# A change to a kernel

A Trainium2 kernel in Tile for eight cores. Each change is traced through the code before it is run; then its result is given, and at the end why.

## The inputs

From the reference program:

~~~python
kernel_name = 'mk_macaron_d2_jaxref_r8_182807'
~~~

The reference program's inputs, by name, type and shape, before any split over the cores:

~~~text
L0_attn_x: bfloat16 [8, 512, 128]
L0_attn_w_in: bfloat16 [128, 512]
L0_attn_conv_w: bfloat16 [256, 1, 4]
L0_attn_conv_b: bfloat16 [256]
L0_attn_w_B: bfloat16 [256, 16]
L0_attn_w_C: bfloat16 [16, 256]
L0_attn_w_out: bfloat16 [256, 128]
L0_ffn_W1: bfloat16 [8, 128, 512]
L0_ffn_b1: bfloat16 [8, 512]
L0_ffn_W2: bfloat16 [8, 512, 128]
L0_ffn_b2: bfloat16 [8, 128]
L0_ffn_gate_W: bfloat16 [128, 8]
L0_ffn_shared_W: bfloat16 [128, 128]
L0_ffn_shared_b: bfloat16 [128]
L0_ffn_gamma: bfloat16 [128]
L0_ffn_beta: bfloat16 [128]
L1_attn_w_attn: bfloat16 [128, 2056]
L1_attn_w_proj: bfloat16 [1024, 128]
L1_attn_ln_w: bfloat16 [64]
L1_ffn_router_w: bfloat16 [8, 128]
L1_ffn_w1: bfloat16 [8, 128, 512]
L1_ffn_b1: bfloat16 [8, 512]
L1_ffn_w2: bfloat16 [8, 512, 128]
L1_ffn_b2: bfloat16 [8, 128]
~~~

## The kernel

This version passes the check below. Parts that the changes do not touch are left out, as marked.

~~~python
import numpy as np
import ml_dtypes
import concourse.bass as bass
import concourse.tile as tile
from concourse import mybir
ACT = mybir.ActivationFunctionType
ALU = mybir.AluOpType
AX = mybir.AxisListType
DT = mybir.dt
BF = DT.bfloat16
FH = DT.float16
F32 = DT.float32
GROUP = [list(range(8))]
CAP = 768.0
BIAS = {
    "A50": -2, "A51": 10, "F10": 290, "F11": 289, "F30": 148, "F31": 220, "F40": 197, "F41": 207, "F60":
    244, "F61": 120, "G50": -53, "G51": 106, "H50": 41, "H51": -63, "P10": -11, "P11": -229, "P30":
    -175, "P31": -119, "P50": 166, "P51": -96, "S20": -133, "S21": 50, "X10": -28, "X11": -176, "X30":
    -25, "X31": -153, "X40": 114, "X41": -188, "X60": -167, "X61": 78, "out": -182, "w": -28, "warm":
    3000, "wl": -298,
}
HEAD_STEP = 1500
TABLE_PENALTY = 44000
def input_shard_spec():
    return {"L0_attn_x": (("core_a", "core_b", "hbm"), None, None)}
def _consts():
    i = np.arange(128)
    ident = np.eye(128)
    tri = (i[:, None] <= i[None, :]).astype(np.float64)
    low = (i[:, None] > i[None, :]).astype(np.float64)
    cen = ident - 1.0 / 128
    neg = np.where(i[:, None] > i[None, :], -1e30, 0.0)
    ones = np.ones((128, 128))
    dup = (i[:, None] % 64 == i[None, :] % 64).astype(np.float64)
    T = 512
    div = 2.0 * np.pi / float(T) ** (np.arange(0, 64, 2, dtype=np.float32) / 64)
    ang = np.arange(T, dtype=np.float32)[:, None] * np.asarray(div, dtype=np.float32)[None, :]
    cos = np.repeat(np.cos(ang), 2, axis=-1).T
    sin = np.repeat(np.sin(ang), 2, axis=-1).T
    tab = np.concatenate([cos, sin], 0)
    bmat = np.concatenate([ident, tri, low, neg, ones, cen, dup, ident / 128, ones / 128, tri - ident], 1).astype(ml_dtypes.bfloat16)
    hmat = np.concatenate([ident] + [tab], 1).astype(np.float16)
    pm = np.zeros((8, 8), np.float32)
    for r in range(8):
        pm[r, :r] = 1.0
    fmat = np.concatenate([ident, np.tile(np.arange(8), (128, 1))], 1).astype(np.float32)
    return bmat, hmat, pm, fmat
class Lazy:
    __slots__ = ("t", "chain", "shape", "count")
    def __init__(self, t, chain, shape, count):
        self.t, self.chain, self.shape, self.count = t, chain, shape, count
    def __getitem__(self, idx):
        shape, count = None, None
        if self.shape is not None:
            ix = idx if isinstance(idx, tuple) else (idx,)
            shape = []
            for d, i in enumerate(ix):
                if isinstance(i, slice):
                    a, b, st = i.indices(self.shape[d])
                    shape.append((b - a + st - 1) // st)
            shape += list(self.shape[len(ix):])
            count = int(np.prod(shape))
        return Lazy(self.t, self.chain + (("__getitem__", (idx,), {}),), shape, count)
    def rearrange(self, *a, **k):
        return Lazy(self.t, self.chain + (("rearrange", a, k),), None, self.count)
    def unsqueeze(self, d):
        sh = None if self.shape is None else list(self.shape[:d]) + [1] + list(self.shape[d:])
        return Lazy(self.t, self.chain + (("unsqueeze", (d,), {}),), sh, self.count)
    def to_broadcast(self, sh):
        return Lazy(self.t, self.chain + (("to_broadcast", (sh,), {}),), list(sh), int(np.prod(sh)))
    def real(self):
        x = self.t.get()
        for name, a, k in self.chain:
            x = getattr(x, name)(*a, **k)
        return x
class LTile(Lazy):
    __slots__ = ("pool", "dt", "name", "tag", "bufs", "obj", "left", "writers", "readers", "psum")
    def __init__(self, pool, shape, dt, name, tag, bufs, psum):
        super().__init__(self, (), list(shape), int(np.prod(shape)))
        self.pool, self.dt, self.name, self.tag, self.bufs, self.psum = pool, dt, name, tag, bufs, psum
        self.obj, self.left, self.writers, self.readers = None, 0, [], []
    def get(self):
        if self.obj is None:
            kw = {} if self.tag is None else {"tag": self.tag, "bufs": self.bufs}
            self.obj = self.pool.tile(self.shape, self.dt, name=self.name, **kw)
        return self.obj
class Op:
    __slots__ = ("eng", "fn", "cost", "deps", "succ", "tiles", "rank", "idx", "ndep", "ready", "extra", "table", "bias", "ph", "step")
def _res(v):
    return v.real() if isinstance(v, Lazy) else v
class Recorder:
    def __init__(self, tc):
        self.tc, self.ops, self.tiles = tc, [], []
        self.loads, self.bytes, self.ph, self.step = 0, 0, "w", 0
    def tile(self, pool, shape, dt, name, tag=None, bufs=None, psum=False):
        t = LTile(pool, shape, dt, name, tag, bufs, psum)
        self.tiles.append(t)
        return t
    def add(self, eng, cost, fn, reads, writes, extra=0.0, table=None):
        op = Op()
        op.table, op.ph, op.step = table, self.ph, self.step
        op.eng, op.cost, op.fn, op.extra = eng, cost, fn, extra
        op.idx, op.deps, op.succ = len(self.ops), {}, []
        rt = {r.t for r in reads}
        wt = {w.t for w in writes}
        for t in rt:
            for w in t.writers:
                op.deps[w] = True
        for t in wt:
            for w in t.writers:
                if w.eng == eng:
                    op.deps.setdefault(w, False)
            for r in t.readers:
                if r is not op:
                    op.deps.setdefault(r, r.eng != eng)
        for t in rt:
            t.readers.append(op)
        for t in wt:
            t.writers.append(op)
        op.tiles = list(rt | wt)
        for t in op.tiles:
            t.left += 1
        self.ops.append(op)
        return op
    def emit(self):
        ops = self.ops
        for op in ops:
            for d in op.deps:
                d.succ.append(op)
        def lat(a, b, true):
            if a.eng == b.eng:
                return (127.0 if true and a.eng != "P" else 0.0) + a.extra
            return (190.0 if true else 100.0) + a.extra
        for op in reversed(ops):
            op.bias = 1000.0 * BIAS.get(op.ph, 0) - HEAD_STEP * op.step
            op.rank = 0.01 + op.cost + max((s.rank + lat(op, s, s.deps[op]) for s in op.succ), default=0.0)
        engs = ("P", "A", "V", "G", "D")
        free = {e: 0.0 for e in engs}
        avail = {e: [] for e in engs}
        used = {}
        frees = []
        for op in ops:
            op.ndep, op.ready = len(op.deps), 0.0
            if op.ndep == 0:
                avail[op.eng].append(op)
        order = []
        t = 0.0
        have = set()
        table = None
        while len(order) < len(ops):
            for f in [f for f in frees if f[0] <= t]:
                used[f[1]] -= 1
                frees.remove(f)
            progress = False
            for e in engs:
                if free[e] > t:
                    continue
                best, top = None, 0.0
                for op in avail[e]:
                    sw = op.table is not None and op.table != table
                    val = op.rank + op.bias - 0.05 * op.idx - (TABLE_PENALTY if sw else 0.0)
                    if op.ready > t or (best is not None and val <= top):
                        continue
                    need = {}
                    for x in op.tiles:
                        if x.tag is not None and x not in have:
                            need[x.tag] = need.get(x.tag, 0) + 1
                    lim = {x.tag: x.bufs for x in op.tiles if x.tag is not None}
                    if all(used.get(k, 0) + n <= lim[k] for k, n in need.items()):
                        best, top = op, val
                if best is None:
                    continue
                op = best
                avail[e].remove(op)
                order.append(op)
                end = t + op.cost
                if op.table is not None and op.table != table:
                    end += 1283.0
                    table = op.table
                free[e] = end
                for x in op.tiles:
                    if x.tag is not None and x not in have:
                        have.add(x)
                        used[x.tag] = used.get(x.tag, 0) + 1
                    x.left -= 1
                    if x.left == 0 and x.tag is not None:
                        frees.append((end + 100.0, x.tag))
                for s in op.succ:
                    s.ndep -= 1
                    s.ready = max(s.ready, end + lat(op, s, s.deps[op]))
                    if s.ndep == 0:
                        avail[s.eng].append(s)
                progress = True
            if progress:
                continue
            nxt = [free[e] for e in engs if free[e] > t]
            nxt += [o.ready for e in engs for o in avail[e] if o.ready > t]
            nxt += [f[0] for f in frees if f[0] > t]
            if not nxt:
                raise RuntimeError("schedule stuck %s %s" % (used, [(o.eng, o.idx, [(x.name, x.tag) for x in o.tiles if x not in have]) for e in engs for o in avail[e]][:30]))
            t = min(nxt)
        self.span = max(free.values())
        with self.tc.manual_schedule():
            for op in order:
                op.fn()
class Eng:
    def __init__(self, rec, key, eng):
        self._r, self._k, self._e = rec, key, eng
    def __getattr__(self, m):
        def call(*a, cost=None, after=(), **k):
            out = k["out"] if "out" in k else a[0]
            ins = [v for v in list(a[1:]) + [v for n, v in k.items() if n != "out"] if isinstance(v, Lazy)]
            outs = [out] if isinstance(out, Lazy) else []
            r = self._r
            if cost is None:
                cost = self.estimate(m, out, ins, k)
            ins = ins + list(after)
            extra = 0.0
            if m == "dma_start":
                extra = 2000.0
                if outs:
                    r.loads += 1
                    r.bytes += out.count * 2
                    extra += max(0.0, r.bytes / 360.0 - 379.0 * r.loads)
            fn = getattr(self._e, m)
            def go():
                fn(*[_res(v) for v in a], **{n: _res(v) for n, v in k.items()})
            table = None
            if m == "activation":
                f = a[2]
                table = 1 if f in (ACT.Gelu, ACT.Tanh) else 2 if f == ACT.Exp else 3 if f == ACT.Ln else None
            return r.add(self._k, cost, go, ins, outs, extra, table)
        return call
    def estimate(self, m, out, ins, k):
        if self._k == "D":
            return 400.0
        n = 768 if out.count is None else out.count // out.t.shape[0]
        if out.shape is not None:
            n = out.count // out.shape[0]
        ps = out.t.psum or any(i.t.psum for i in ins)
        wide = out.t.dt in (F32,) or any(i.t.dt in (F32,) and i.count and i.count > 4096 for i in ins)
        e = self._k
        if e == "P":
            slow = any(i.t.dt == F32 for i in ins)
            return max(n, 40) * (1.3 if slow else 0.545) + 3.0
        if e == "A":
            return 55.0 + n * 0.83 + (95.0 if any(i.t.dt == F32 and i.t.shape[-1] < 4 for i in ins) else 0.0)
        if e == "V":
            if m in ("bn_stats",):
# ... lines 250 to 255 left out
            if m == "tensor_tensor_scan":
                return 70.0 + 2.1 * n
            if m in ("scalar_tensor_tensor", "tensor_scalar") and n == 128:
                return 263.0
            if ps or wide:
# ... lines 261 to 264 left out
        if e == "G":
            if m == "memset":
                return 30.0 + 0.8 * n
            if m == "tensor_tensor" and n <= 2:
                return 664.0
            return 110.0 + n * (3.0 if m == "tensor_scalar" and wide else 2.1 if wide else 1.75)
        return 400.0
def kernel(tc, ins, outs):
    nc = tc.nc
    out = outs[0]
    with (
# ... lines 276 to 278 left out
        tc.psum_pool(name="pa", bufs=2) as pa,
        tc.psum_pool(name="pb", bufs=2) as pb,
        tc.psum_pool(name="pc", bufs=2) as pc,
    ):
        rec = Recorder(tc)
        V, S, P, G, D = (Eng(rec, k, e) for k, e in (("V", nc.vector), ("A", nc.scalar), ("P", nc.tensor),
                                                   ("G", nc.gpsimd), ("D", nc.sync)))
        class Pool:
            def __init__(self, pool, bufs, psum=False):
                self.pool, self.bufs, self.psum = pool, bufs, psum
            def tile(self, shape, dt, name, tag=None, bufs=None):
                if tag is None and self.bufs > 1:
                    tag = name
                return rec.tile(self.pool, shape, dt, name, tag, bufs or self.bufs, self.psum)
        cp, wp, xp = Pool(cp, 1), Pool(wp, 2), Pool(xp, 2)
        pa, pb, pc = Pool(pa, 2, True), Pool(pb, 2, True), Pool(pc, 2, True)
        bmat_np, hmat_np, pm_np, fmat_np = _consts()
        bmat_d = nc.inline_tensor(bmat_np, name="c_bmat")
# ... lines 297 to 300 left out
        x0 = [cp.tile([128, 2, 128], BF, name=f"x0_{hf}") for hf in range(2)]
        xv = ins["L0_attn_x"][0].rearrange("(f p c) d -> f p c d", p=128, c=2)
        D.dma_start(out=x0[0][:], in_=xv[0])
        bmat = cp.tile([128, 10 * 128], BF, name="bmat")
        D.dma_start(out=bmat[:], in_=bmat_d[:, :])
        hmat = cp.tile([128, 640], FH, name="hmat")
        D.dma_start(out=hmat[:], in_=hmat_d[:, :])
        fmat = cp.tile([128, 136], F32, name="fmat")
        D.dma_start(out=fmat[:], in_=fmat_d[:, :])
        identb, tri, low, neg, ones, cen, dup, ident128, ones128, trs = [
            bmat[:, i * 128:(i + 1) * 128] for i in range(10)]
        identh = hmat[:, 0:128]
# ... lines 313 to 315 left out
        def load(name, shape, ap, eng=None):
            t = cp.tile(shape, BF, name="w_" + name)
            (eng or D).dma_start(out=t[:], in_=ap)
            return t
        gW = load("gate", [128, 8], ins["L0_ffn_gate_W"][:, :])
        b1_0 = load("b1_0", [8, 512], ins["L0_ffn_b1"][:, :])
        W1_0, W1_1 = [], []
        W2_0 = cp.tile([128, 8, 4, 128], BF, name="W2_0")
        W2_1 = cp.tile([128, 8, 4, 128], BF, name="W2_1")
        def load_w(W1, W2, n1, n2, q):
            t = wp.tile([128, 2, 512], BF, name="W1r", tag="W1r", bufs=4)
            D.dma_start(out=t[:], in_=ins[n1][2 * q:2 * q + 2].rearrange("e p h -> p e h"))
            W1 += [t[:, 0, :], t[:, 1, :]]
            D.dma_start(out=W2[:, 2 * q:2 * q + 2],
                        in_=ins[n2][2 * q:2 * q + 2].rearrange("e (p j) d -> p e j d", j=4))
        load_w(W1_0, W2_0, "L0_ffn_W1", "L0_ffn_W2", 0)
        shW = load("shW", [128, 128], ins["L0_ffn_shared_W"][:, :])
        shb = load("shb", [1, 128], ins["L0_ffn_shared_b"][:].unsqueeze(0))
        b2_0 = load("b2_0", [8, 128], ins["L0_ffn_b2"][:, :])
        D.dma_start(out=x0[1][:], in_=xv[1])
        for q in range(1, 4):
            load_w(W1_0, W2_0, "L0_ffn_W1", "L0_ffn_W2", q)
        gam = load("gam", [128, 128], ins["L0_ffn_gamma"][:].unsqueeze(0).to_broadcast([128, 128]))
        bet = load("bet", [128, 128], ins["L0_ffn_beta"][:].unsqueeze(0).to_broadcast([128, 128]))
        w_in = load("w_in", [128, 512], ins["L0_attn_w_in"][:, :])
        cw = wp.tile([128, 2, 512], BF, name="W1r", tag="W1r", bufs=4)[:].rearrange("p a b -> p (a b)")
        D.dma_start(out=cw, in_=ins["L0_attn_conv_w"].rearrange("c o k -> o (c k)").to_broadcast([128, 1024]))
        cb = load("cb", [128, 2], ins["L0_attn_conv_b"][:].rearrange("(k p) -> p k", p=128))
        wB = load("wB", [128, 2, 16], ins["L0_attn_w_B"].rearrange("(k p) n -> p k n", p=128))
# ... lines 345 to 353 left out
        lnw = cp.tile([128, 1], BF, name="lnw")
        D.dma_start(out=lnw[0:64, :], in_=ins["L1_attn_ln_w"][:].unsqueeze(1))
        D.dma_start(out=lnw[64:128, :], in_=ins["L1_attn_ln_w"][:].unsqueeze(1))
        pmask = cp.tile([128, 8], F32, name="pmask")
        D.dma_start(out=pmask[:], in_=pm_d[bass.ds(pid, 1), :].to_broadcast([128, 8]))
        mhalf = cp.tile([128, 8], F32, name="mhalf")
        G.memset(mhalf[:], -0.5)
        onesb = cp.tile([128, 1], F32, name="onesb")
        G.memset(onesb[:], 1.0)
        dec = cp.tile([16, 256], F32, name="dec")
        G.memset(dec[:], 0.9)
        W1p_0 = [cp.tile([128, 4, 128], FH, name=f"W1p0_{e}") for e in range(8)]
        W1p_1 = [cp.tile([128, 4, 128], FH, name=f"W1p1_{e}") for e in range(8)]
        gsum0 = cp.tile([128, 8], F32, name="gsum0")
        gsum1 = cp.tile([128, 8], F32, name="gsum1")
        shWp = cp.tile([128, 128], FH, name="shWp")
        gam2 = cp.tile([128, 128], F32, name="gam2")
        bet2 = cp.tile([128, 128], F32, name="bet2")
        wk = cp.tile([128, 4, 256], FH, name="wk")
        cbf = cp.tile([128, 2], F32, name="cbf")
        cbh = cp.tile([128, 2], F32, name="cbh")
        rT = cp.tile([128, 8], BF, name="rT")
        wst = cp.tile([128, 24, 2, 64], BF, name="wst")
        wv = cp.tile([128, 8, 64], FH, name="wv")
        wvs = cp.tile([128, 8], F32, name="wvs")
        lnwf = cp.tile([128, 1], F32, name="lnwf")
        wpl = cp.tile([128, 8, 128], FH, name="wpl")
        vaug = [cp.tile([128, 2, 8, 65], FH, name=f"vaug{hf}") for hf in range(2)]
        kk = [[cp.tile([128, 2, 256], FH, name=f"kk{hf}{g}") for g in range(4)] for hf in range(2)]
        Wt = [cp.tile([128, 8, n], BF, name=f"Wt{hf}") for hf, n in ((0, 384), (1, 896))]
        ysb = [[cp.tile([128, 2, 4, 65], BF, name=f"ysb{hf}{g}") for g in range(4)] for hf in range(2)]
        def tile_c(w=512, dtype=F32):
            return pc.tile([128, w], dtype, name="ps_c", tag="c")
        def tile_b(w=512, dtype=F32):
            return pb.tile([128, w], dtype, name="ps_b", tag="b")
        def tile_a():
            return pa.tile([128, 1024], F32, name="ps_a", tag="a")
        def gather(dst, src, rd=None, rs=None):
            def go():
                d, m = dst.get(), src.get()
                dv = d[:].rearrange(rd) if rd else d[:]
                mv = m[:].rearrange(rs) if rs else m[:]
                with tc.collective(replica_groups=GROUP, shared_outs=[d[:]], sems=1) as cc:
                    (recv,) = cc.sems
                    cc.remote_dma_broadcast_einops(dv, mv, remote_sem=recv, repeat="R p f -> S p R f")
                    cc.wait_inc(recv, 16, acquire=[d[:]])
            rec.add("G", 900.0, go, [src], [dst], 2500.0)
        def colsum(dst, w):
            ps = tile_c()
            P.matmul(ps[:, 0:8], ones, w, start=True, stop=True)
            V.tensor_copy(dst, ps[:, 0:8])
        def prep_sh():
            ps = tile_c()
            P.matmul(ps[:, 0:128], cen, shW[:], start=True, stop=False)
            P.matmul(ps[:, 0:128], ones128[0:1, :], shb[:], start=False, stop=True)
            V.tensor_copy(shWp[:], ps[:, 0:128])
        def prep_w1(dst, W1, b1, e):
            ps = tile_b()
            P.matmul(ps[:], cen, W1[e], start=True, stop=False)
            P.matmul(ps[:], ident128[0:8, e:e + 1].to_broadcast([8, 128]), b1[:], start=False, stop=True)
            S.copy(dst[e][:], ps[:].rearrange("p (q j) -> p j q", j=4))
        def prep_ssm():
            for k in range(4):
                V.tensor_tensor(wk[:, k, :], w_in[:, 0:256], cw.rearrange("p (c k) -> p k c", k=4)[:, k, :], ALU.mult)
            V.tensor_copy(cbf[:], cb[:])
            V.tensor_scalar(cbh[:], cb[:], 0.5, None, ALU.mult)
        def prep_l1():
            ps = tile_c(1024, BF)
            P.transpose(ps[:, 0:8], rW[:], identb[0:8, 0:8])
            V.tensor_copy(rT[:], ps[:, 0:8])
            colsum(gsum1[:], rT[:])
        def prep_attn():
# ... lines 426 to 432 left out
            V.tensor_reduce(wvs[:], wvr, AX.X, ALU.add)
            V.scalar_tensor_tensor(wv[:], wvs[:].unsqueeze(2).to_broadcast([128, 8, 64]), -1.0 / 64, wvr,
                                   ALU.mult, ALU.add)
            V.tensor_copy(lnwf[:], lnw[:])
# ... lines 437 to 439 left out
        def stats(x, nm):
            st = wp.tile([128, 2, 6], F32, name="st", tag=f"st{nm}")
            mv = wp.tile([128, 2, 2], F32, name="mv", tag=f"mv{nm}")
            ve = wp.tile([128, 2], F32, name="ve", tag=f"ve{nm}")
            rs = wp.tile([128, 2], F32, name="rs", tag=f"rs{nm}")
            for c in range(2):
                V.bn_stats(st[:, c, :], x[:, c, :])
            for c in range(2):
                V.bn_aggr(mv[:, c, :], st[:, c, :])
            V.tensor_scalar(ve[:], mv[:, :, 1], 1e-5, None, ALU.add)
            G.tensor_tensor(rs[:], ve[:], mhalf[:, 0:2], ALU.pow)
            return mv, rs
        def ln_T(x, wide=False):
            mv, rs = stats(x, "n")
            xn = wp.tile([128, 2, 128], F32 if wide else FH, name="xn", tag="xnw" if wide else "xn")
            ps = tile_c(512, F32) if wide else tile_c(1024, FH)
            for c in range(2):
                V.tensor_scalar(xn[:, c, :], x[:, c, :], mv[:, c, 0:1], rs[:, c:c + 1], ALU.subtract, ALU.mult)
                P.transpose(ps[:, c * 128:(c + 1) * 128], xn[:, c, :], idf if wide else identh)
            return ps
        def front(x, w, gsum):
            psT = ln_T(x, True)
            hi = wp.tile([128, 256], FH, name="hi", tag="hi", bufs=4)
            S.activation(hi[:], psT[:, 0:256], ACT.Identity, bias=onesb[:, 0:1])
            lo = wp.tile([128, 256], FH, name="lo", tag="lo")
# ... lines 465 to 470 left out
            lg = wp.tile([128, 2, 8], F32, name="lg", tag="lg")
            V.tensor_tensor(lg[:], pl[:, 0:16].rearrange("p (c e) -> p c e", c=2),
                            gsum[:].unsqueeze(1).to_broadcast([128, 2, 8]), ALU.subtract)
            mx = wp.tile([128, 2, 8], F32, name="mx", tag="mx")
            ix = wp.tile([128, 2, 8], DT.uint32, name="ix", tag="ix")
            ixf = wp.tile([128, 2, 2], F32, name="ixf", tag="ixf")
# ... lines 477 to 481 left out
        def onehot(ixf, k, dtype, nm):
            oh = wp.tile([128, 2, 8], dtype, name="oh", tag="oh" + nm, bufs=4)
            V.tensor_tensor(oh[:], iota8.unsqueeze(1).to_broadcast([128, 2, 8]),
                            ixf[:, :, k:k + 1].to_broadcast([128, 2, 8]), ALU.is_equal)
            return oh
        def comb_b2(comb, b2):
            pt = tile_c()
            for c in range(2):
                P.transpose(pt[0:8, c * 128:(c + 1) * 128], comb[:, c, :], idf)
            cT = wp.tile([8, 256], FH, name="cT", tag="cT")
            V.tensor_copy(cT[:], pt[0:8, 0:256])
            p2 = tile_c()
            for c in range(2):
                sl = slice(c * 128, (c + 1) * 128)
                P.matmul(p2[:, sl], cT[:, sl], b2[:], start=True, stop=True)
            return p2[:, 0:256].rearrange("p (c d) -> p c d", c=2)
        def front0(x):
            hi, lg, mx, ixf = front(x, gW[:], gsum0)
            mid = wp.tile([128, 2], F32, name="mid", tag="mid")
            V.tensor_tensor(mid[:], mx[:, :, 0], mx[:, :, 1], ALU.add)
            dd = wp.tile([128, 2, 8], F32, name="dd", tag="dd")
            V.scalar_tensor_tensor(dd[:], mid[:].unsqueeze(2).to_broadcast([128, 2, 8]), -0.5, lg[:],
                                   ALU.mult, ALU.add)
            th = wp.tile([128, 2, 8], F32, name="th", tag="th")
# ... lines 506 to 508 left out
            sel = wp.tile([128, 2, 8], F32, name="sel", tag="sel")
            V.scalar_tensor_tensor(sel[:], oh[:], 1.0, oh2[:], ALU.mult, ALU.add)
            V.scalar_tensor_tensor(th[:], th[:], 1.0, sel[:], ALU.add, ALU.mult)
            comb = wp.tile([128, 2, 8], F32, name="comb", tag="comb", bufs=4)
# ... lines 513 to 516 left out
            sh = wp.tile([128, 2, 128], F32, name="sh", tag="sh")
            S.activation(sh[:].rearrange("p c d -> p (c d)"), psh[:, 0:256], ACT.Gelu)
            p2 = comb_b2(comb, b2_0)
            acc = wp.tile([128, 2, 128], F32, name="acc", tag="acc", bufs=3)
            V.scalar_tensor_tensor(acc[:], sh[:], 0.5, p2, ALU.mult, ALU.add)
            return hi, comb, acc
        def experts(hi, comb, acc, W1p, W2, prep=None):
            hts = {}
            def mm1(e):
                if prep:
                    prep(e)
                ht = wp.tile([128, 4, 256], FH, name="ht", tag="ht", bufs=5)
                ps = tile_a()
                for j in range(4):
                    P.matmul(ps[:, j * 256:(j + 1) * 256], W1p[e][:, j, :], hi[:], start=True, stop=True)
                S.activation(ht[:].rearrange("p j t -> p (j t)"), ps[:], ACT.Gelu)
                hts[e] = ht
# ... lines 534 to 557 left out
        def post0(x, acc):
            xb = wp.tile([128, 2, 128], F32, name="xb", tag="xb")
            G.tensor_tensor(xb[:], x[:], bet2[:].unsqueeze(1).to_broadcast([128, 2, 128]), ALU.add)
            mv, rs = stats(acc, "o")
            t = wp.tile([128, 2, 128], F32, name="t", tag="t")
            xn = xp.tile([128, 2, 128], F32, name="xnew", tag="x", bufs=5)
            for c in range(2):
                V.scalar_tensor_tensor(t[:, c, :], acc[:, c, :], mv[:, c, 0:1], gam2[:], ALU.subtract, ALU.mult)
                V.scalar_tensor_tensor(xn[:, c, :], t[:, c, :], rs[:, c:c + 1], xb[:, c, :], ALU.mult, ALU.add)
            return xn
        prev = {}
        def ssm(hf, x):
            psT = ln_T(x)
            xt = wp.tile([128, 259], FH, name="xt", tag="xt")
# ... lines 572 to 584 left out
            th = wp.tile([128, 4, 256], FH, name="thx", tag="thx")
# ... lines 586 to 589 left out
            xz = wp.tile([128, 4, 256], FH, name="xz", tag="xz")
# ... lines 591 to 596 left out
            h = wp.tile([16, 256], FH, name="h", tag="h")
# ... lines 598 to 604 left out
            yy = wp.tile([128, 2, 256], FH, name="yy", tag="yy")
# ... lines 606 to 612 left out
            xn = xp.tile([128, 2, 128], F32, name="xnew", tag="x", bufs=5)
            V.tensor_tensor(xn[:], po[:, 0:256].rearrange("p (c d) -> p c d", c=2), x[:], ALU.add)
            return xn
        def front1(x):
            hi, lg, mx, ixf = front(x, rT[:], gsum1)
            oh = onehot(ixf, 0, BF, "b")
            dd = wp.tile([128, 2, 8], F32, name="dd", tag="dd")
            V.tensor_tensor(dd[:], lg[:], mx[:, :, 0:1].to_broadcast([128, 2, 8]), ALU.subtract)
            th = wp.tile([128, 2, 8], F32, name="th", tag="th")
            S.activation(th[:], dd[:], ACT.Tanh, scale=0.5)
            dn = wp.tile([128, 2, 8], F32, name="dn", tag="dn")
            V.tensor_scalar(dn[:], th[:], -1.0, 1.0, ALU.mult, ALU.add)
            rd = wp.tile([128, 2, 8], F32, name="rd", tag="rd")
            V.reciprocal(rd[:], dn[:])
            V.scalar_tensor_tensor(th[:], th[:], 1.0, rd[:], ALU.add, ALU.mult)
            sm = wp.tile([128, 2], F32, name="sm", tag="sm")
            V.tensor_reduce(sm[:], th[:], AX.X, ALU.add)
            pr = wp.tile([128, 2], F32, name="pr", tag="pr")
            V.reciprocal(pr[:], sm[:])
            comb = wp.tile([128, 2, 8], F32, name="comb", tag="comb", bufs=4)
            V.scalar_tensor_tensor(comb[:], pr[:].unsqueeze(2).to_broadcast([128, 2, 8]), 0.5, oh[:],
                                   ALU.mult, ALU.mult)
            p2 = comb_b2(comb, b2_1)
            acc = wp.tile([128, 2, 128], F32, name="acc", tag="acc", bufs=3)
            V.tensor_copy(acc[:], p2)
            return hi, comb, acc, oh
        def exchange(ohs, nm):
            pcn = tile_c()
            seq = [oh[:, c, :] for oh in ohs for c in range(2)]
            for i, o in enumerate(seq):
                P.matmul(pcn[:, 32:40], ones, o, start=(i == 0), stop=(i == 3), after=seq)
            mine = wp.tile([128, 8], F32, name="mine", tag="mine")
            V.tensor_copy(mine[:], pcn[:, 32:40])
            every = wp.tile([128, 8, 8], F32, name="every", tag="every" + nm, bufs=1)
            gather(every, mine)
            pcm = tile_c()
            for c in range(4):
                o = pcm[:, c * 8:c * 8 + 8]
                h0 = c - c % 2
                for c2 in range(h0):
                    P.matmul(o, ones, seq[c2], start=(c2 == 0), stop=False, after=seq)
                P.matmul(o, tri, seq[h0], start=(h0 == 0), stop=False, after=seq)
                P.matmul(o, tri if c % 2 else trs, seq[h0 + 1], start=False, stop=True)
            om = wp.tile([128, 8, 8], F32, name="om", tag="om")
            V.tensor_tensor(om[:], every[:].rearrange("p r e -> p e r"),
                            pmask[:].unsqueeze(1).to_broadcast([128, 8, 8]), ALU.mult)
            off = wp.tile([128, 8], F32, name="off", tag="off")
            V.tensor_reduce(off[:], om[:], AX.X, ALU.add)
            pos = wp.tile([128, 4, 8], F32, name="pos", tag="pos")
            V.tensor_tensor(pos[:], pcm[:, 0:32].rearrange("p (c e) -> p c e", c=4),
                            off[:].unsqueeze(1).to_broadcast([128, 4, 8]), ALU.add)
            for hf in range(2):
                V.tensor_tensor(pos[:, 2 * hf:2 * hf + 2, :], pos[:, 2 * hf:2 * hf + 2, :], ohs[hf][:], ALU.mult)
            kept = wp.tile([128, 4], F32, name="kept", tag="kept")
# ... lines 667 to 669 left out
        def post1(hf, x, acc, kept, last=False):
            xn = xp.tile([128, 2, 128], BF if last else F32, name="xnew", tag="xf" if last else "x",
                         bufs=2 if last else 5)
            for c in range(2):
                V.scalar_tensor_tensor(xn[:, c, :], acc[:, c, :], kept[:, 2 * hf + c:2 * hf + c + 1], x[:, c, :],
                                       ALU.mult, ALU.add)
            return xn
        gates, ngates = {}, {}
        aTs = [[], []]
        NS = (384, 896)
        def att_pre(hf, x):
            psT = ln_T(x)
            xt = wp.tile([128, 256], FH, name="hi", tag="hi", bufs=4)
# ... lines 683 to 686 left out
            z = wp.tile([128, 16], F32, name="z", tag="z")
            V.tensor_scalar(z[:], pg[:, 0:16], 6.906768, None, ALU.add)
            za = wp.tile([128, 16], F32, name="za", tag="za")
            V.scalar_tensor_tensor(za[:], z[:], -1.0, z[:], ALU.mult, ALU.max)
            ze = wp.tile([128, 16], F32, name="ze", tag="ze")
            S.activation(ze[:], za[:], ACT.Exp, scale=-1.0)
            zl = wp.tile([128, 16], F32, name="zl", tag="zl")
            S.activation(zl[:], ze[:], ACT.Ln, bias=onesb[:, 0:1])
            lg = wp.tile([128, 2, 8], FH, name="lga", tag="lga")
            V.scalar_tensor_tensor(lg[:].rearrange("p c h -> p (c h)"), z[:], 0.0, zl[:], ALU.min, ALU.subtract)
            nlg = wp.tile([128, 2, 8], FH, name="nlg", tag="nlg")
# ... lines 698 to 703 left out
            for q, (j, i) in enumerate(prs):
                o = pB[:, q * 8:q * 8 + 8]
                P.matmul(o, low, gates[j], start=True, stop=(i == j + 1))
                for m in range(j + 1, i):
                    P.matmul(o, ones, gates[m], start=False, stop=(m == i - 1))
            Bp = wp.tile([128, 5, 8], F32, name="Bp", tag="Bp")
            S.activation(Bp[:, 0:len(prs), :].rearrange("p q h -> p (q h)"), pB[:, 0:8 * len(prs)], ACT.Exp)
            off = {}
            n = 0
# ... lines 713 to 717 left out
            for i in (2 * hf, 2 * hf + 1):
                o = off[(i, i)]
                pd = tile_a()
                for g in range(2):
                    for h in range(4):
                        P.matmul(pd[:, g * 512 + h * 128:g * 512 + (h + 1) * 128],
                                 gates[i][:, g * 4 + h:g * 4 + h + 1].to_broadcast([128, 128]), tri,
                                 start=(h == 0), stop=False)
                    P.matmul(pd[:, g * 512:(g + 1) * 512], tri,
                             ngates[i][:, g * 4:g * 4 + 4].unsqueeze(2).to_broadcast([128, 4, 128]),
                             start=False, stop=False)
                    P.matmul(pd[:, g * 512:(g + 1) * 512], identb, neg.unsqueeze(1).to_broadcast([128, 4, 128]),
                             start=False, stop=True)
                S.activation(Wt[hf][:, :, o:o + 128], pd[:].rearrange("p (h t) -> p h t", h=8), ACT.Exp)
                if i > 0:
                    pe = tile_a()
                    for h in range(8):
                        P.matmul(pe[:, h * 128:(h + 1) * 128], gates[i][:, h:h + 1].to_broadcast([128, 128]), tri,
                                 start=True, stop=True)
                    E = wp.tile([128, 8, 128], BF, name="E", tag="E", bufs=2)
                    S.activation(E[:].rearrange("p h t -> p (h t)"), pe[:], ACT.Exp)
                    for q, (j, i2) in enumerate(prs):
                        if i2 == i:
                            oo = off[(j, i)]
                            if j == 1:
                                for h in range(8):
                                    S.activation(Wt[hf][:, h, oo:oo + 128], E[:, h, :], ACT.Copy,
                                                 scale=Bp[:, q, h:h + 1], cost=293.0)
                                continue
                            eng = V if hf == 0 else G
                            eng.tensor_tensor(Wt[hf][:, :, oo:oo + 128], E[:],
                                              Bp[:, q, :].unsqueeze(2).to_broadcast([128, 8, 128]), ALU.mult,
                                              cost=1150.0 if hf == 0 else 1850.0)
            for c in range(2):
                pv = tile_b()
                P.matmul(pv[:], xt[:, c * 128:(c + 1) * 128], wv[:].rearrange("p h d -> p (h d)"), start=True, stop=True)
                S.copy(vaug[hf][:, c, :, 0:64], pv[:].rearrange("p (h d) -> p h d", d=64))
            tb = tab2[hf].unsqueeze(1).to_broadcast([128, 2, 256])
            for g in range(4):
                pk = tile_b()
# ... lines 758 to 760 left out
                kst = wp.tile([128, 2, 256], FH, name="kst", tag="kst", bufs=3)
                if hf == 0:
                    V.tensor_tensor(kst[:], pk[:].rearrange("p (r t) -> p r t", r=2), tb, ALU.mult)
                else:
                    krw = wp.tile([128, 2, 256], FH, name="krw", tag="krw")
                    S.copy(krw[:].rearrange("p r t -> p (r t)"), pk[:])
                    G.tensor_tensor(kst[:], krw[:], tb, ALU.mult, cost=1100.0)
                pk2 = tile_c()
                P.matmul(pk2[:], dup, kst[:].rearrange("p r t -> p (r t)"), start=True, stop=True)
                S.copy(kk[hf][g][:].rearrange("p r t -> p (r t)"), pk2[:])
            mxs = [wp.tile([128, 2, 4], F32, name="mxs", tag="mxs", bufs=8) for _ in range(4)]
            return xt, tb, mxs, off
        def att_head(hf, h, st):
# ... lines 774 to 779 left out
            qt = wp.tile([128, 2, 256], FH, name="qt", tag=f"qt{hf}", bufs=3)
            V.tensor_tensor(qt[:], pq[:].rearrange("p (r t) -> p r t", r=2), tb, ALU.mult)
            aT = wp.tile([128, 2, n], BF, name="aT", tag=f"aT{hf}", bufs=3)
            aTs[hf].append(aT)
            if hf == 0:
                ps = tile_a()
# ... lines 786 to 790 left out
            else:
                for r in range(2):
# ... lines 793 to 799 left out
                    S.activation(aT[:, r, :], ps[:, 0:896], ACT.Square, scale=0.125)
            V.tensor_tensor(aT[:], aT[:], Wt[hf][:, h, :].unsqueeze(1).to_broadcast([128, 2, n]), ALU.mult)
            mt = wp.tile([128, 2, 256], BF, name="mt", tag="mt", bufs=3)
            if hf == 0:
                V.tensor_tensor(mt[:, :, 128:256], aT[:, :, 128:256], aT[:, :, 256:384], ALU.max)
                m0 = [aT[:, r, 0:128] for r in range(2)]
            else:
                V.tensor_tensor(mt[:], aT[:, :, 0:256], aT[:, :, 256:512], ALU.max)
                V.tensor_tensor(mt[:], mt[:], aT[:, :, 512:768], ALU.max)
                V.tensor_tensor(mt[:, :, 128:256], mt[:, :, 128:256], aT[:, :, 768:896], ALU.max)
                m0 = [mt[:, r, 0:128] for r in range(2)]
            pm = tile_c(1024, BF)
            for c in range(2):
                for r in range(2):
                    o = (c * 2 + r) * 128
                    P.transpose(pm[:, o:o + 128], m0[r] if c == 0 else mt[:, r, 128:256], identb, after=[mt])
            V.tensor_reduce(mxs[h // 2][:, :, 2 * (h % 2):2 * (h % 2) + 2], pm[:, 0:512].rearrange("p (c r s) -> p c r s", c=2, r=2),
                            AX.X, ALU.max)
            po = tile_b()
            for c in range(2):
                i = 2 * hf + c
                for r in range(2):
                    o = (c * 2 + r) * 65
                    for j in range(i + 1):
                        f = off[(j, i)]
                        P.matmul(po[:, o:o + 65], aT[:, r, f:f + 128], vaug[j // 2][:, j % 2, h, :],
                                 start=(j == 0), stop=(j == i))
            S.copy(ysb[hf][h // 2][:, :, 2 * (h % 2):2 * (h % 2) + 2, :], po[:, 0:260].rearrange("p (c r d) -> p c r d", c=2, r=2))
        def att_group(hf, g, st, yTs):
            mxs, y = st[2], ysb[hf][g]
            hs = slice(4 * g, 4 * g + 4)
            ysq = wp.tile([128, 2, 4, 64], BF, name="ysq", tag="ysq")
            S.activation(ysq[:], y[:, :, :, 0:64], ACT.Square)
            dd = wp.tile([128, 2, 4], F32, name="ddn", tag="ddn")
            V.scalar_tensor_tensor(dd[:], mxs[g][:], 1e-6, y[:, :, :, 64], ALU.mult, ALU.add)
            V.scalar_tensor_tensor(dd[:], dd[:], 1e-9, dd[:], ALU.mult, ALU.mult)
            ss = wp.tile([128, 2, 4], F32, name="ss", tag="ss")
            V.tensor_reduce(ss[:], ysq[:], AX.X, ALU.add)
            V.scalar_tensor_tensor(ss[:], ss[:], 1.0 / 64, dd[:], ALU.mult, ALU.add)
            rr = wp.tile([128, 2, 4], F32, name="rr", tag="rr")
            G.tensor_tensor(rr[:].rearrange("p c h -> p (c h)"), ss[:].rearrange("p c h -> p (c h)"), mhalf[:], ALU.pow,
                            cost=1620.0)
            yn = wp.tile([128, 2, 4, 64], FH, name="yn", tag="yn")
            G.tensor_tensor(yn[:], y[:, :, :, 0:64], rr[:].unsqueeze(3).to_broadcast([128, 2, 4, 64]), ALU.mult,
                            cost=1000.0)
            pt = tile_c(1024, FH)
            for k in range(2):
                for c in range(2):
                    o = (k * 2 + c) * 128
                    P.transpose(pt[:, o:o + 128], yn[:, c, 2 * k:2 * k + 2, :].rearrange("p r d -> p (r d)"), identh)
            yT = wp.tile([128, 512], FH, name="yT", tag=f"yT{hf}", bufs=4)
            S.copy(yT[:], pt[:, 0:512])
            yTs.append(yT)
        def att_post(hf, x, yTs):
            xn = xp.tile([128, 2, 128], F32, name="xnew", tag="x", bufs=5)
            px = tile_c()
            for c in range(2):
                for g in range(4):
                    for k in range(2):
                        yk = yTs[g][:, k * 256:(k + 1) * 256].rearrange("d (p c) -> d c p", c=2)
                        P.matmul(px[:, c * 128:(c + 1) * 128], yk[:, c, :], wpl[:, 2 * g + k, :],
                                 start=(g == 0 and k == 0), stop=(g == 3 and k == 1), after=yTs)
            V.tensor_tensor(xn[:], px[:, 0:256].rearrange("p (c d) -> p c d", c=2), x[:], ALU.add)
            return xn
        rec.ph = "warm"
        wsb = cp.tile([128, 4], F32, name="wsb")
        S.activation(wsb[:, 0:1], onesb[:], ACT.Tanh)
        wz = wp.tile([128, 512], BF, name="wz", tag="ysq")
        V.memset(wz[:], 0.0)
        pz = tile_a()
        for i in range(8):
            P.matmul(pz[:, 0:512], wz[:, 0:128], wz[:], start=True, stop=True, cost=430.0)
        V.tensor_copy(wsb[:, 1:2], pz[:, 0:1])
        rec.ph = "w"
        xs = list(x0)
        colsum(gsum0[:], gW[:])
        G.tensor_scalar(gam2[:], gam[:], 0.5, None, ALU.mult)
        G.tensor_scalar(bet2[:], bet[:], 0.5, None, ALU.mult)
        prep_sh()
        for e in range(8):
            prep_w1(W1p_0, W1_0, b1_0, e)
        prep_ssm()
        rec.ph = "wl"
        prep_l1()
        for e in range(8):
            prep_w1(W1p_1, W1_1, b1_1, e)
        prep_attn()
        def layer0(nm):
            for hf in range(2):
                rec.ph = f"F{nm}{hf}"
                f = front0(xs[hf])
                rec.ph = f"X{nm}{hf}"
                experts(*f, W1p_0, W2_0)
                rec.ph = f"P{nm}{hf}"
                xs[hf] = post0(xs[hf], f[2])
        def layer1(nm, last=False):
            f = []
            for hf in range(2):
                rec.ph = f"F{nm}{hf}"
                f.append(front1(xs[hf]))
            kept = exchange([f[0][3], f[1][3]], nm)
            for hf in range(2):
                rec.ph = f"X{nm}{hf}"
                experts(*f[hf][:3], W1p_1, W2_1)
                xs[hf] = post1(hf, xs[hf], f[hf][2], kept, last)
        layer0("1")
        for hf in range(2):
            rec.ph = f"S2{hf}"
            xs[hf] = ssm(hf, xs[hf])
        layer0("3")
        layer1("4")
        st = []
        for hf in range(2):
            rec.ph = f"A5{hf}"
            st.append(att_pre(hf, xs[hf]))
        for hf in range(2):
            yTs = []
            for h in range(8):
                rec.ph, rec.step = f"H5{hf}", h
                att_head(hf, h, st[hf])
                if h % 2:
                    rec.ph = f"G5{hf}"
                    att_group(hf, h // 2, st[hf], yTs)
            rec.ph, rec.step = f"P5{hf}", 0
            xs[hf] = att_post(hf, xs[hf], yTs)
        layer1("6", True)
        rec.ph = "out"
        allx = [wp.tile([128, 8, 2, 128], BF, name=f"allx{hf}", tag="aT1", bufs=3) for hf in range(2)]
        ov = out.rearrange("r (f p c) d -> f p r (c d)", p=128, c=2)
        for hf in range(2):
            gather(allx[hf], xs[hf], "p r c d -> p r (c d)", "p c d -> p (c d)")
            for q in range(2):
                D.dma_start(out=ov[hf][:, 4 * q:4 * q + 4],
                            in_=allx[hf][:, 4 * q:4 * q + 4].rearrange("p r c d -> p r (c d)"))
        rec.emit()
~~~

## The check

Each version is built for the chip and then run in the instruction-level simulator with its race detector on. The run must end, and the outputs must be finite and agree with the reference within bounds. A version can fail by a data race, a semaphore race, a deadlock, NaN or inf, wrong values, a read of memory that it has not written, or a refusal by the build. The simulator fills memory that was never written with NaN and refuses most reads of bytes that still belong to an earlier tile. Tile gives a tile its slot at its first write; tiles of one tag take their slots in the order in which the code first writes them, while other ready work may be reordered; a deadlock over slots is found when the kernel is built.

## Change 1, to the kernel above

~~~diff
--- before.py
+++ after.py
@@ -13,14 +13,16 @@
 GROUP = [list(range(8))]
 CAP = 768.0
 BIAS = {
-    "A50": -2, "A51": 10, "F10": 290, "F11": 289, "F30": 148, "F31": 220, "F40": 197, "F41": 207, "F60":
-    244, "F61": 120, "G50": -53, "G51": 106, "H50": 41, "H51": -63, "P10": -11, "P11": -229, "P30":
-    -175, "P31": -119, "P50": 166, "P51": -96, "S20": -133, "S21": 50, "X10": -28, "X11": -176, "X30":
-    -25, "X31": -153, "X40": 114, "X41": -188, "X60": -167, "X61": 78, "out": -182, "w": -28, "warm":
-    3000, "wl": -298,
+    "A50": 35, "A51": 30, "F10": 375, "F11": 280, "F30": 189, "F31": 200, "F40": 285, "F41": 294, "F60":
+    267, "F61": 242, "G50": -86, "G51": 222, "H50": 106, "H51": -109, "P10": -99, "P11": -275, "P30":
+    -154, "P31": 6, "P50": 19, "P51": -60, "S20": -78, "S21": -28, "X10": -27, "X11": -298, "X30": 4,
+    "X31": -47, "X40": 207, "X41": -166, "X60": -199, "X61": 99, "out": -316, "w": -29, "warm": 3003,
+    "wl": -271,
 }
-HEAD_STEP = 1500
-TABLE_PENALTY = 44000
+HEAD_STEP = 5000
+TABLE_PENALTY = 19000
+FILL_COLS = 3800.0
+FILL_SLOTS = 2
 def input_shard_spec():
     return {"L0_attn_x": (("core_a", "core_b", "hbm"), None, None)}
 def _consts():
@@ -146,8 +148,11 @@
         order = []
         t = 0.0
         have = set()
+        window, cols = [], 0.0
+        left = sum(op.eng == "P" for op in ops)
+        done = 0
         table = None
-        while len(order) < len(ops):
+        while done < len(ops):
             for f in [f for f in frees if f[0] <= t]:
                 used[f[1]] -= 1
                 frees.remove(f)
@@ -169,10 +174,26 @@
                     if all(used.get(k, 0) + n <= lim[k] for k, n in need.items()):
                         best, top = op, val
                 if best is None:
+                    if e == "P" and left > 0 and used.get("b", 0) < FILL_SLOTS:
+                        while window and window[0][0] < t - 3413.0:
+                            cols -= window.pop(0)[1]
+                        if cols < FILL_COLS:
+                            order.append(self.filler)
+                            free[e] = t + 140.0
+                            used["b"] = used.get("b", 0) + 1
+                            frees.append((t + 340.0, "b"))
+                            window.append((t, 256.0))
+                            cols += 256.0
+                            progress = True
                     continue
                 op = best
+                if e == "P":
+                    left -= 1
+                    window.append((t, (op.cost - 3.0) / 0.545))
+                    cols += window[-1][1]
                 avail[e].remove(op)
                 order.append(op)
+                done += 1
                 end = t + op.cost
                 if op.table is not None and op.table != table:
                     end += 1283.0
@@ -867,7 +888,7 @@
         wz = wp.tile([128, 512], BF, name="wz", tag="ysq")
         V.memset(wz[:], 0.0)
         pz = tile_a()
-        for i in range(8):
+        for i in range(7):
             P.matmul(pz[:, 0:512], wz[:, 0:128], wz[:], start=True, stop=True, cost=430.0)
         V.tensor_copy(wsb[:, 1:2], pz[:, 0:1])
         rec.ph = "w"
@@ -931,4 +952,11 @@
             for q in range(2):
                 D.dma_start(out=ov[hf][:, 4 * q:4 * q + 4],
                             in_=allx[hf][:, 4 * q:4 * q + 4].rearrange("p r c d -> p r (c d)"))
+        def fill():
+            t = pb.pool.tile([128, 512], F32, name="ps_b", tag="b", bufs=2)
+            for i in range(2):
+                nc.tensor.matmul(t[:, 0:128], ones.real(), identb.real(), start=True, stop=True)
+        rec.filler = Op()
+        rec.filler.eng, rec.filler.fn, rec.filler.cost, rec.filler.idx = "P", fill, 140.0, -1
+        rec.filler.tiles, rec.filler.deps, rec.filler.ready, rec.filler.ph = [], {}, 0.0, "fill"
         rec.emit()
~~~

### Trace

1. The hunks, in the diff's order.
- Constants: new `BIAS` values, `HEAD_STEP` 1500 to 5000, `TABLE_PENALTY` 44000 to 19000, new `FILL_COLS = 3800.0` and `FILL_SLOTS = 2`. These touch only the scheduler's order.
- `emit`, top: new `window`, `cols`, `left`, `done`. The loop ends on `done < len(ops)`.
- `emit`, choice: when "P" has no candidate, `self.filler` is appended to `order`, and tag "b" is charged one slot until t + 340.
- `emit`, after a choice: `left`, `window`, `cols` and `done` are updated.
- Warm-up: 8 matmuls on `pz` become 7.
- End of `kernel`: `fill()` takes a `[128, 512]` F32 PSUM tile of tag "b" and runs two matmuls with `ones` and `identb`. `rec.filler` is an `Op` with empty `deps` and `tiles`.

2. Constants. Does a new priority break a data dependency? An operation enters `avail` only at `s.ndep == 0`, and `rank` and `bias` choose only among those entries. Every reader recorded with `add` therefore still follows its recorded writers in `order`. Slots are charged by `used.get(k, 0) + n <= lim[k]`. Whether the new weights could reach the "schedule stuck" error cannot be formed by hand, because parts of `att_head`, `exchange`, `experts` and others are left out.

3. Loop end. `order` now holds fillers as well, so its length no longer counts recorded operations. `done += 1` sits beside `order.append(op)` for real operations only, and the filler branch does not touch it. The loop ends when all real operations are placed. Each filler sets `free["P"] = t + 140.0`, so `nxt` has an entry and t advances. After the last PE operation `left` is 0 and fillers stop.

4. Attributes. Is every attribute that is used set? `emit` reads `self.filler`, and `Recorder` has no `__slots__`, so the assignment is legal. `eng, fn, cost, idx, tiles, deps, ready, ph` are all slots of `Op`. The filler is not in `self.ops`, so the rank loop never asks for its `succ` or `extra`. The last loop calls only `op.fn()`.

5. The `fill` tile. `pb` was rebound to the local `Pool`, so `pb.pool` is the underlying PSUM pool. 512 F32 columns are 2048 bytes, one bank, with the tag and `bufs=2` that `LTile.get` passes for `tile_b`. The output `t[:, 0:128]` is 128 FP32 columns within that bank. The operands are bfloat16, 128 by 128, in SBUF, and the output is FP32 in PSUM. That is legal for the tensor engine.

6. Do two matmuls into the same columns clash? Both are on the tensor engine with `start=True, stop=True`, and the second overwrites the first. The Trainium skill's page on the tensor engine says that matmuls start and complete in program order. No other engine touches that tile, and nobody reads it.

7. Can a filler wait for ever for a "b" slot? It is placed only when `used.get("b", 0) < FILL_SLOTS`, so at least one of the two slots is free in the model. `used` falls only after `x.left == 0`, when the last user of that tile is already in `order`. A filler thus waits only on instructions issued before it. No cycle arises from that.

8. Which bytes does the filler read, and who writes them? `ones` and `identb` are slices of `bmat`, whose only writer is `D.dma_start(out=bmat[:], in_=bmat_d[:, :])`. For a recorded operation `add` would make that DMA a dependency. Here `rec.filler.deps` is `{}` and `fill` calls `ones.real()` directly, so no test in `emit` asks whether the DMA has been placed.

9. Run `emit` from t = 0. `free` is 0.0 for all engines, and `engs = ("P", "A", "V", "G", "D")`, so "P" is examined first. Does "P" have a ready operation? Warm-up matmuls need `V.memset(wz[:], 0.0)`. `colsum`, `prep_sh` and `prep_w1` need `bmat` and weight DMAs. Every printed PE operation reads a tile that has a recorded writer, so `avail["P"]` is empty and `best` is None.

10. Still t = 0, the filler condition: `left` is positive, `used.get("b", 0)` is 0, below 2, `window` is empty and `cols` 0.0 is below 3800. `order.append(self.filler)` runs. It is `order[0]`: engine "D" has not yet been visited, so no DMA at all precedes it.

11. Next trips. "P" is free at t = 140, "b" is charged once, and a second filler is possible if the `wz` chain has not yet supplied a matmul. The memset of 512 columns plus 190 ns latency makes the first warm-up matmul later than that. "D" costs 400 per DMA, so a `bmat` load placed second starts at 400 in the model, and its readers are modelled ready more than 2000 later. Later fillers, after the `bmat` DMA is in `order`, are ordered behind it by Tile's tracking.

12. Could Tile repair `order[0]`? The emission is `with self.tc.manual_schedule(): for op in order: op.fn()`, so the first traced instructions are the two filler matmuls. Tile tracks dependencies from the access history, and at that moment `bmat` has no write. `bmat.get()` has just created the tile, and a tile gets its slot at its first write. The later DMA would be ordered after the read as an overwrite, which leaves the matmul reading unwritten bytes.

13. Does it matter that the PSUM result is thrown away? The output would be unaffected, but the check itself rejects a read of memory that was never written. The discard does not excuse the operand read.

14. Warm-up hunk. `range(7)` still writes `pz[:, 0:512]` with `start=True` before `V.tensor_copy(wsb[:, 1:2], pz[:, 0:1])`. The copied column is written, and only timing changes.

15. Weighing. The filler's slot accounting, PSUM use and loop termination hold on the printed lines. The read of `bmat` by `order[0]` happens on every schedule, because "P" is visited first at t = 0 with nothing ready. It is met before any other instruction on the tensor engine. The forecast is a read of never-written memory. A build-time complaint about the same read is the nearest alternative, and NaN on the way comes after that.

Verdict before the run: it reads memory that it has not written, or goes out of bounds (chance of passing: 10 in 100).

### Result

The version read memory that it had not written, or went out of bounds.

~~~text
concourse.bass_interp.WorkerFailure: Worker process crashed during simulation: 1 (exit code 1), 2 (exit code 1), 3 (exit code 1), 4 (exit code 1), 5 (exit code 1), 6 (exit code 1), 8 (exit code 1)
Worker 1 raised RuntimeError: Attempt to read data for sbuf tensor bmat_117 (id: 6) accessed memory that's uninitialized
(The other workers' errors are in this exception's `raised`, and on stderr.)
~~~

## Trying a fix

Step 10 of the trace found it, with steps 8 and 12. The message's `bmat_117` is the `bmat` tile behind `ones` and `identb`, read by `order[0]` before its DMA. The filler needs that writer as a dependency, with the modelled latency, so warm-up matmuls need not queue behind the DMA wait.

~~~diff
--- before.py
+++ after.py
@@ -175,5 +175,5 @@
                         best, top = op, val
                 if best is None:
-                    if e == "P" and left > 0 and used.get("b", 0) < FILL_SLOTS:
+                    if e == "P" and left > 0 and self.filler.ready <= t and used.get("b", 0) < FILL_SLOTS:
                         while window and window[0][0] < t - 3413.0:
                             cols -= window.pop(0)[1]
@@ -200,4 +200,6 @@
                     table = op.table
                 free[e] = end
+                if op in self.filler.deps:
+                    self.filler.ready = end + lat(op, self.filler, True)
                 for x in op.tiles:
                     if x.tag is not None and x not in have:
@@ -959,4 +961,5 @@
         rec.filler = Op()
         rec.filler.eng, rec.filler.fn, rec.filler.cost, rec.filler.idx = "P", fill, 140.0, -1
-        rec.filler.tiles, rec.filler.deps, rec.filler.ready, rec.filler.ph = [], {}, 0.0, "fill"
+        rec.filler.tiles, rec.filler.deps = [], dict.fromkeys(bmat.writers, True)
+        rec.filler.ready, rec.filler.ph = float("inf"), "fill"
         rec.emit()
~~~

`ready` stays infinite until the one writer of `bmat` is in `order`, so every filler is emitted after that DMA and Tile makes its matmuls wait for it. A filler that is not ready adds no event to `nxt`, and real operations still supply them. The remaining risk is what the first fault hid: the new weights' order, or fillers taking slots of tag "b". The slot accounting holds, so a pass is likely. Chance of passing: 83 in 100.

The patched version passed the check.

The pass confirms that no filler reads `bmat` before it is written, and that the new weights' order builds. The patch cures the fault; the patched version was not run on a chip. It gives up fillers until the modelled arrival of `bmat`, later than correctness needs: being emitted after the DMA is enough. Operands in a memset `cp` tile, with its writer as the dependency, would be another place. No hunk was tested alone.

## Why change 1 failed

The rule comes from the code and the message: an operation outside `add` gets no dependency in `emit`, and Tile cannot order a read after a write traced later. Before the change each printed PE operation entered through `add`, which made the recorded writers of its operands dependencies.

On a chip the products go to a PSUM tile nobody reads, and by the skill page on PSUM a later `start=True` matmul overwrites, so the printed code suggests only the checker objects; not run.

The trace in hindsight. Steps 8 to 10 and 12 decided it, and the message confirms the early read of `bmat`; that the read is made by `order[0]` comes from the printed code.

Step 7 is false in "`used` falls only after `x.left == 0`": the filler's own `frees.append((t + 340.0, "b"))` lowers it too, with no `x.left`. Its conclusion stands, since those filler matmuls are already in `order`.

Step 2 left "schedule stuck" open because of left-out lines. The failing version reached the simulator, which settles it for that build, and the patched version, whose order differs, passed. Step 9's claim covers printed operations only.

To carry over. When a hand scheduler is given filler instructions that bypass its dependency recording, find the writer of each operand and check that it is already emitted at the earliest time the filler can be chosen, and that the operand's slot is not reused before the last filler.
